# A change to a kernel

A Trainium2 kernel in raw Bass. Each change is traced through the code before it is run; then its result is given, and at the end why.

## The inputs

From the reference program:

~~~python
kernel_name = 'mk_conv_preact_d1_conv_nchw256_r4_8531d2'
_drawn_inputs = setup_inputs
def setup_inputs(seed: int=0):
    np.random.seed(seed)
    _w = jnp.asarray
    def _rec_inputs():
        import jax
        import jax.numpy as jnp
        _gk = jax.random.key(seed)
        x = -0.0003929 + 0.9999 * jax.random.normal(jax.random.fold_in(_gk, 1), (16, 64, 16, 16), jnp.float32)
        return x
    x = _rec_inputs()
    def _L0_conv_setup():
        import jax, jax.numpy as jnp
        import numpy as np
        HEADS = 8
        DIM_HEAD = 16
        key = jax.random.key(seed)
        k1, k2, k3, k4 = jax.random.split(key, 4)
        dim, hidden = (64, HEADS * DIM_HEAD)
        x = jax.random.normal(k1, (16, dim, 16, 16), dtype=jnp.float32)
        w_qkv = jax.random.normal(k2, (hidden * 3, dim), dtype=jnp.float32) * (1.0 / np.sqrt(dim))
        w_out = jax.random.normal(k3, (dim, hidden), dtype=jnp.float32) * (1.0 / np.sqrt(hidden))
        b_out = jax.random.normal(k4, (dim,), dtype=jnp.float32) * 0.01
        return {'x': x, 'w_qkv': w_qkv, 'w_out': w_out, 'b_out': b_out}
    _L0_conv_all = _L0_conv_setup()
    _L0_conv_in = {k: v for k, v in _L0_conv_all.items() if k in ('w_qkv', 'w_out', 'b_out')}
    del _L0_conv_all
    return {'x': x, 'L0_conv_w_qkv': _L0_conv_in['w_qkv'], 'L0_conv_w_out': _L0_conv_in['w_out'], 'L0_conv_b_out': _L0_conv_in['b_out']}
def setup_inputs(seed=0):
    import zlib
    import numpy as np
    out = dict(_drawn_inputs(seed))
    spreads = {}
    factors = {'L0_conv_b_out': 5.426}
    for name, (base, spread) in spreads.items():
        noise = np.random.default_rng([zlib.crc32(name.encode()), seed]).standard_normal(out[name].shape)
        drawn = base * np.exp(spread * noise) if base else spread * noise
        out[name] = jnp.asarray(drawn.astype(out[name].dtype))
    for name, factor in factors.items():
        out[name] = (out[name] * factor).astype(out[name].dtype)
    return out
~~~

## The kernel

This version passes the check below. Lines that stand in the diff are not repeated here, as marked.

~~~python
import concourse.bass as bass
# ... lines 2 to 8 stand in the diff
    BATCH, C, N = x.shape
# ... lines 10 to 44 stand in the diff
    load_of = {p: i for i, ps in enumerate(LOADS) for p in ps}
    with ExitStack() as ctx:
        def sb(name, shape, dt=F32):
            return ctx.enter_context(nc.sbuf_tensor(name, shape, dt))
        def bank(name):
            return ctx.enter_context(nc.psum_tensor(name + "_bank", [128, 512], F32))
        def sem(name):
            return ctx.enter_context(nc.semaphore(name))
# ... lines 53 to 58 stand in the diff
        scrap = sb("scrap", [128, 1])
        w_sb = sb("w_sb", [HID, 3, C])
        wq, wk, wv = (w_sb[:, i, :] for i in range(3))
        woT = sb("woT", [HID, C])
# ... lines 63 to 70 stand in the diff
        mv = sb("mv", [128, PAIRS, 2])
        gmv = sb("gmv", [128, PAIRS, 2])
        dev = sb("dev", [128, PAIRS])
        var = sb("var", [128, PAIRS])
        rstd = sb("rstd", [128, PAIRS])
        nmax = sb("nmax", [128, BATCH])
        psum_d = sb("psum_d", [128, BATCH])
        rsum = sb("rsum", [128, BATCH])
        P = sb("P", [128, BATCH, N])
# ... lines 80 to 86 stand in the diff
        k_bank = [bank("k0"), bank("k1")]
        pt_bank = [bank("pt0"), bank("pt1")]
        xt_bank = bank("xt")
# ... lines 90 to 103 stand in the diff
        gmv_done = sem("gmv_done")
        dev_done = sem("dev_done")
        var_done = sem("var_done")
        rstd_done = sem("rstd_done")
        xn_done = sem("xn_done")
        k_ps = sem("k_ps")
# ... lines 110 to 122 stand in the diff
        m_ps = sem("m_ps")
        m_done = [sem("m_done0"), sem("m_done1")]
# ... lines 125 to 130 stand in the diff
        @block.sync
        def _(sp):
            def load_x(i):
                lo, hi = LOADS[i][0], LOADS[i][-1] + 1
                sp.dma_start(x_sb[:, lo:hi, :], x_v[:, lo:hi, :]).then_inc(x_in[i], 16)
            load_x(0)
            sp.dma_start(w_sb[:, :, :], w_qkv.rearrange("(t d) c -> d t c", t=3)).then_inc(w_in, 16)
            load_x(1)
            load_x(2)
            sp.dma_start(wo[:, :], w_out).then_inc(wo_in, 16)
            load_x(3)
            for half in range(2):
                sp.dma_start(bias[C * half:C * half + C, :], b_out).then_inc(bias_in, 16)
            for p in range(PAIRS):
# ... lines 145 to 150 stand in the diff
                return nc.gpsimd.affine_select(out=tile, in_=tile, compare_op=op, fill=fill, base=base,
                                               pattern=pattern, channel_multiplier=mult)
            nc.gpsimd.memset(ident[:, :], 0.0).then_inc(step_set, 1)
            pool.wait_ge(step_set, 1)
            keep(ident[:, :], ALU.not_equal, 1.0, 0, 1, [[-1, 128]]).then_inc(ident_set, 1)
            nc.gpsimd.memset(head_mask[:, :], 1.0).then_inc(step_set, 1)
            pool.wait_ge(step_set, 2)
            keep(head_mask[:, :], ALU.is_ge, 0.0, 0, 1, [[-DH, HEADS]]).then_inc(step_set, 1)
            pool.wait_ge(step_set, 3)
            keep(head_mask[:, :], ALU.is_ge, 0.0, DH - 1, -1, [[DH, HEADS]]).then_inc(mask_set, 1)
            def inverse_std(p):
# ... lines 162 to 175 stand in the diff
        def _(act):
            act.wait_ge(zeros_set, 1)
# ... lines 178 to 192 stand in the diff
                    b = 2 * p + half
                    nc.scalar.activation(P[:, b, :], k_bank[p % 2][:, half * N:(half + 1) * N], EXP,
# ... lines 195 to 221 stand in the diff
        def _(dve):
            def moments(p):
                dve.wait_ge(x_in[load_of[p]], 16)
                nc.vector.bn_stats(stats6[:, p, :], x_sb[:, p, :]).then_inc(bn_done, 1)
            def aggregate(p):
                dve.wait_ge(bn_done, p + 1)
                nc.vector.bn_aggr(mv[:, p, :], stats6[:, p, :]).then_inc(mv_done, 1)
            def scale_means(i):
                ps = STATS[i]
                lo, hi = ps[0], ps[-1] + 1
                dve.wait_ge(gmean_ps, i + 1)
                nc.vector.scalar_tensor_tensor(gmv[:, lo:hi, :], at_bank[:, 2 * lo:2 * hi], -1.0 / PER_GROUP,
                                               eps_row[:, 0:hi - lo, :], ALU.mult, ALU.add).then_inc(gmv_done, 1)
            def deviation(i):
                ps = STATS[i]
                lo, hi = ps[0], ps[-1] + 1
                dve.wait_ge(gmv_done, i + 1)
                nc.vector.tensor_tensor(dev[:, lo:hi], mv[:, lo:hi, 0], gmv[:, lo:hi, 0],
                                        ALU.add).then_inc(dev_done, 1)
            def variance(i):
                dve.wait_ge(dev_done, i + 1)
                for p in STATS[i]:
                    nc.vector.scalar_tensor_tensor(var[:, p:p + 1], dev[:, p:p + 1], dev[:, p:p + 1], gmv[:, p, 1:2],
                                                   ALU.mult, ALU.subtract).then_inc(var_done, 1)
            def normalise(p):
                dve.wait_ge(rstd_done, p + 1)
                nc.vector.tensor_scalar(xn[:, p, :], x_sb[:, p, :], gmv[:, p, 0:1], rstd[:, p:p + 1],
                                        ALU.add, ALU.mult).then_inc(xn_done, 1)
            def maxima(p):
# ... lines 251 to 256 stand in the diff
                nc.vector.reciprocal(rsum[:, lo:hi], psum_d[:, lo:hi]).then_inc(rsum_done, 1)
            def scale_b(g):
                ps = GROUPS[g]
                n = 2 * len(ps)
# ... lines 261 to 267 stand in the diff
                half, ps = 0, GROUPS[g]
                rows = slice(C * half, C * half + C)
# ... lines 270 to 276 stand in the diff
                    dve.wait_ge(bias_in, 32)
# ... lines 278 to 284 stand in the diff
            dve.wait_ge(ident_set, 1)
            columns = ident[:, :].rearrange("p (g j) -> p g j", j=PER_GROUP)
# ... lines 287 to 297 stand in the diff
        def _(pe):
            def warm(n):
                for _ in range(n):
                    nc.tensor.matmul(y_bank[:, 0:256], zeros[:, 0:128], zeros[:, :], start=True, stop=True)
# ... lines 302 to 328 stand in the diff
                        last = nc.tensor.transpose(pt_bank[p % 2][:, c0:c0 + 128],
                                                   P[:, 2 * p + half, ch * 128:(ch + 1) * 128], ident[:, :])
# ... lines 331 to 338 stand in the diff
                    pe.wait_ge(at_done, g)
                c0 = (p - GROUPS[g][0]) * HID
                for ch in range(CH):
                    for half in range(2):
                        rows = slice(C * half, C * half + C)
# ... lines 344 to 369 stand in the diff
                pe.wait_ge(b_done, g + 1)
# ... lines 371 to 377 stand in the diff
                g = group_of[p]
                for half in range(2):
                    pe.wait_ge(m_done[half], g + 1)
                earlier = [q for q in range(p) if y_banks[q] is y_banks[p]]
                if earlier:
                    pe.wait_ge(y_done, earlier[-1] + 1)
# ... lines 384 to 390 stand in the diff
                ps = STATS[i]
                lo, hi = ps[0], ps[-1] + 1
                pe.wait_ge(mv_done, hi)
                if i == 0:
                    pe.wait_ge(same_set, 1)
                else:
                    pe.wait_ge(gmv_done, i)
                nc.tensor.matmul(at_bank[:, 2 * lo:2 * hi], same_group[:, :, :], mv[:, lo:hi, :],
                                 start=True, stop=True).then_inc(gmean_ps, 1)
                if i == 0:
                    warm(WARM[1])
            def turn_wk(_):
                pe.wait_ge(ident_set, 1)
                pe.wait_ge(w_in, 16)
                nc.tensor.transpose(pt_bank[0][0:C, 0:HID], wk, ident[:, :]).then_inc(wkT_ps, 1)
            def turn_wo(_):
# ... lines 407 to 423 stand in the diff
    import numpy as np
    import concourse.bacc as bacc
    from concourse.bass_utils import run_bass_kernel_spmd
    nc = bacc.Bacc("TRN2", target_bir_lowering=False, num_devices=1)
    batch, c, h, w = x.shape
    arrays = {
        "x": np.ascontiguousarray(x).reshape(batch, c, h * w),
        "w_qkv": np.ascontiguousarray(L0_conv_w_qkv),
        "w_out": np.ascontiguousarray(L0_conv_w_out),
        "b_out": np.ascontiguousarray(L0_conv_b_out).reshape(c, 1),
    }
    args = [nc.dram_tensor(n, a.shape, mybir.dt.from_np(a.dtype), kind="ExternalInput").ap() for n, a in arrays.items()]
    y = nc.dram_tensor("y", (batch, c, h * w), mybir.dt.float32, kind="ExternalOutput").ap()
    attention_kernel(nc, *args, y)
    r = run_bass_kernel_spmd(nc, [arrays], core_ids=[0])
    return r.results[0]["y"].reshape(batch, c, h, w)
~~~

## The check

Each version is built for the chip and then run in the instruction-level simulator with its race detector on. The run must end, and the outputs must be finite and agree with the reference within bounds. A version can fail by a data race, a semaphore race, a deadlock, NaN or inf, wrong values, a read of memory that it has not written, or a refusal by the build. The simulator fills memory that was never written with NaN and refuses most reads of bytes that still belong to an earlier tile.

## Change 1, to the kernel above

~~~diff
--- before.py
+++ after.py
@@ -2,7 +2,7 @@
 from concourse import mybir
 from contextlib import ExitStack
 def attention_kernel(nc, x, w_qkv, w_out, b_out, y):
-    F32, BF16 = mybir.dt.float32, mybir.dt.bfloat16
+    F32, F32R, BF16 = mybir.dt.float32, mybir.dt.float32r, mybir.dt.bfloat16
     ALU = mybir.AluOpType
     EXP = mybir.ActivationFunctionType.Exp
     X = mybir.AxisListType.X
@@ -10,35 +10,39 @@
     HID = w_out.shape[1]
     HEADS, DH = 8, HID // 8
     PAIRS = BATCH // 2
+    BLOCK, BLOCKS = 32, HID // 32
     CH = N // 128
     EPS = 1e-5
     PER_GROUP = 2
     STATS = [[0], [1], [2, 3], [4, 5], [6, 7]]
-    GROUPS = [[0, 1, 2, 3], [4, 5, 6, 7]]
+    GROUPS = [[0, 1], [2, 3], [4, 5], [6, 7]]
     LOADS = [[0], [1], [2, 3], [4, 5, 6, 7]]
+    WHOLE = 3
     WARM = [14, 3, 6]
     PE_ORDER = """
-        turn_wk0 group_means0 group_means1 turn_wo0 group_means2 keys0 transpose_x0 head_weights0 keys1
-        transpose_x1 keys2 transpose_p0 group_means3 transpose_x2 keys3 group_means4 transpose_p1 transpose_p2
-        transpose_x3 context0 keys4 keys5 transpose_x4 context1 transpose_p3 transpose_x5 context2 keys6
-        context3 keys7 transpose_p4 heads0 transpose_p5 transpose_p6 transpose_x6 context4 transpose_b0
-        transpose_p7 context5 transpose_x7 context6 project0 context7 outputs0 heads1 outputs1 transpose_b1
-        outputs2 project1 outputs3 outputs4 outputs5 outputs6 outputs7"""
+        turn_wk0 group_means0 turn_wo0 turn_wv0 group_means1 group_means2 transpose_x0 keys0 transpose_x1 keys1
+        transpose_x2 group_means3 keys2 transpose_p0 transpose_x3 group_means4 transpose_p1 keys3 context0
+        context1 transpose_x4 transpose_p2 values0 transpose_x5 keys4 mix0 transpose_p3 transpose_x6 keys5
+        project0 context2 transpose_x7 outputs0 context3 keys6 transpose_p4 values1 outputs1 transpose_p5 keys7
+        mix1 context4 context5 project1 transpose_p6 transpose_p7 values2 outputs2 context6 context7 mix2
+        values3 outputs3 project2 mix3 outputs4 project3 outputs5 outputs6 outputs7"""
     DVE_ORDER = """
-        zero_m0 moments0 aggregate0 moments1 scale_means0 aggregate1 deviation0 variance0 moments2 scale_means1
-        aggregate2 deviation1 moments3 variance1 aggregate3 normalise0 scale_means2 deviation2 moments4
-        variance2 normalise1 maxima0 normalise2 aggregate4 moments5 normalise3 moments6 maxima1 moments7
-        aggregate5 maxima2 scale_means3 aggregate6 deviation3 aggregate7 variance3 maxima3 scale_means4
-        normalise4 deviation4 normalise5 variance4 inverse_sums0 normalise6 maxima4 normalise7 maxima5 maxima6
-        maxima7 inverse_sums1 scale_b0 copy_m0 residual0 residual1 scale_b1 residual2 copy_m1 residual3
-        residual4 residual5 residual6 residual7"""
+        zero_m0 moments0 aggregate0 scale_means0 moments1 deviation0 aggregate1 variance0 moments2 scale_means1
+        aggregate2 moments3 normalise0 aggregate3 deviation1 moments4 variance1 scale_means2 aggregate4
+        deviation2 moments5 variance2 normalise1 maxima0 normalise2 moments6 normalise3 aggregate5 maxima1
+        split_wk0 aggregate6 moments7 scale_means3 aggregate7 deviation3 variance3 inverse_sums0 scale_means4
+        maxima2 deviation4 normalise4 split_high4 normalise5 maxima3 split_low_b4 variance4 mask_v0 split_high5
+        copy_xt5 normalise6 split_low_b5 scale_b0 maxima4 normalise7 copy_m0 split_low_b6 split_low_a6 maxima5
+        split_high7 residual0 maxima6 mask_v1 inverse_sums1 inverse_sums2 copy_pt5 maxima7 scale_b1 residual1
+        copy_m1 copy_xt7 copy_pt6 copy_pt7 inverse_sums3 mask_v2 residual2 scale_b2 mask_v3 residual3 copy_m2
+        scale_b3 residual4 copy_m3 residual5 residual6 residual7"""
     ACT_ORDER = """
-        copy_wk0 copy_wo0 copy_xt0 exps0 copy_g0 copy_xt1 exps1 copy_pt0 exps2 copy_xt2 copy_pt1 exps3 copy_pt2
-        copy_xt3 copy_xt4 exps4 copy_pt3 exps5 copy_xt5 copy_at0 exps6 copy_pt4 exps7 copy_bt0 copy_pt5 copy_xt6
-        copy_pt6 copy_pt7 copy_xt7 copy_m0 copy_at1 copy_bt1 copy_m1"""
+        copy_wk0 copy_wv0 copy_wo0 copy_wk_high0 copy_xt0 copy_xt1 exps0 split_high3 copy_xt2 exps1 copy_pt0
+        copy_xt3 copy_pt1 exps2 copy_at0 copy_xt4 copy_pt2 exps3 split_high6 copy_pt3 copy_xt6 copy_m0 exps4
+        copy_at1 exps5 copy_pt4 exps6 exps7 copy_m1 copy_at2 copy_at3 copy_m2 copy_m3"""
     POOL_ORDER = """
-        inverse_std0 mask_wo0 inverse_std1 inverse_std2 inverse_std3 inverse_std4 inverse_std5 inverse_std6
-        inverse_std7"""
+        inverse_std0 inverse_std1 inverse_std2 inverse_std3 split_low_a3 split_low_b3 inverse_std4 inverse_std5
+        split_low_a4 inverse_std6 split_low_a5 inverse_std7 split_low_b7 split_low_a7"""
     def tasks(order):
         return [(word.rstrip("0123456789"), int(word[len(word.rstrip("0123456789")):])) for word in order.split()]
     group_of = {p: g for g, ps in enumerate(GROUPS) for p in ps}
@@ -53,6 +57,7 @@
         ident = sb("ident", [128, 128])
         same_group = sb("same_group", [128, 64, 2])
         head_mask = sb("head_mask", [128, HEADS])
+        block_mask = sb("block_mask", [128, BLOCK // DH])
         eps_row = sb("eps_row", [128, 2, 2])
         neg_power = sb("neg_power", [128, 2])
         zeros = sb("zeros", [128, 256], BF16)
@@ -63,8 +68,9 @@
         wo = sb("wo", [C, HID])
         bias = sb("bias", [128, 1])
         wkT = sb("wkT", [128, 2, HID])
-        woM = sb("woM", [HID, HEADS, C])
-        G = sb("G", [128, HEADS, C])
+        wvT = sb("wvT", [128, 2, HID])
+        wk_high = sb("wk_high", [128, HID], F32R)
+        wk_low = sb("wk_low", [128, HID], F32R)
         x_sb = sb("x_sb", [128, PAIRS, N])
         xn = sb("xn", [128, PAIRS, N])
         stats6 = sb("stats6", [128, PAIRS, 6])
@@ -80,7 +86,8 @@
         PT = sb("PT", [128, PAIRS, 2, CH, HID])
         xT = sb("xT", [128, PAIRS, CH, 128])
         AT = sb("AT", [128, PAIRS, HID])
-        BT = sb("BT", [128, PAIRS, HID])
+        V = sb("V", [HID, BATCH, BLOCK])
+        parts = sb("parts", [128, PAIRS, 2, N], F32R)
         B = sb("B", [HID, PAIRS, 2, C])
         MT = sb("MT", [128, PAIRS, 2, C])
         y_sb = sb("y_sb", [128, PAIRS, N])
@@ -90,14 +97,16 @@
         at_bank = bank("at")
         chain_bank = bank("chain")
         y_bank = bank("y")
-        y_banks = [y_bank] * GROUPS[-1][0] + [k_bank[0], k_bank[1], y_bank, pt_bank[0]][0:len(GROUPS[-1])]
+        chain_banks = [chain_bank, chain_bank, chain_bank, k_bank[0]]
+        y_banks = [y_bank] * 6 + [k_bank[1], pt_bank[0]]
         x_in = [sem(f"x_in{i}") for i in range(len(LOADS))]
         w_in, wo_in, bias_in = (sem(n) for n in ("w_in", "wo_in", "bias_in"))
-        zeros_set, ident_set, same_set, small_set, mask_set, step_set, mt_zero, wk_zero = (
-            sem(n) for n in ("zeros_set", "ident_set", "same_set", "small_set", "mask_set", "step_set", "mt_zero",
-                             "wk_zero"))
-        wkT_ps, wkT_set, woT_ps, woT_set, woM_set, g_ps, g_set = (
-            sem(n) for n in ("wkT_ps", "wkT_set", "woT_ps", "woT_set", "woM_set", "g_ps", "g_set"))
+        zeros_set, ident_set, same_set, small_set, mask_set, step_set, block_set, mt_zero, pad_zero = (
+            sem(n) for n in ("zeros_set", "ident_set", "same_set", "small_set", "mask_set", "step_set", "block_set",
+                             "mt_zero",
+                             "pad_zero"))
+        wkT_ps, wkT_set, wk_high_set, wk_low_set, wvT_ps, wvT_set, woT_ps, woT_set = (
+            sem(n) for n in ("wkT_ps", "wkT_set", "wk_high_set", "wk_low_set", "wvT_ps", "wvT_set", "woT_ps", "woT_set"))
         bn_done = sem("bn_done")
         mv_done = sem("mv_done")
         gmean_ps = sem("gmean_ps")
@@ -110,13 +119,11 @@
         max_done = sem("max_done")
         exp_done = sem("exp_done")
         xt_ps = sem("xt_ps")
-        xt_done = sem("xt_done")
         pt_ps = sem("pt_ps")
-        pt_done = sem("pt_done")
         at_ps = sem("at_ps")
         at_done = sem("at_done")
-        bt_ps = sem("bt_ps")
-        bt_done = sem("bt_done")
+        v_ps = sem("v_ps")
+        v_done = sem("v_done")
         rsum_done = sem("rsum_done")
         b_ps = sem("b_ps")
         b_done = sem("b_done")
@@ -125,6 +132,15 @@
         y_ps = sem("y_ps")
         y_done = sem("y_done")
         y_out = sem("y_out")
+        SHARED = {"copy_xt": ("act", "dve"), "copy_pt": ("act", "dve"), "split_high": ("act", "dve"),
+                  "split_low_a": ("dve", "pool"), "split_low_b": ("dve", "pool")}
+        shared_done = {(task, who): sem(f"{task}_{who}") for task, pair in SHARED.items() for who in pair}
+        ORDERS = {"act": tasks(ACT_ORDER), "dve": tasks(DVE_ORDER), "pool": tasks(POOL_ORDER)}
+        def wait_shared(engine, task, i):
+            for who in SHARED[task]:
+                if (task, i) in ORDERS[who]:
+                    at = ORDERS[who].index((task, i))
+                    engine.wait_ge(shared_done[task, who], sum(t == task for t, _ in ORDERS[who][:at + 1]))
         x_v = x.rearrange("(p two) c n -> (two c) p n", two=2)
         y_v = y.rearrange("(p two) c n -> (two c) p n", two=2)
         block = ctx.enter_context(nc.Block())
@@ -145,6 +161,11 @@
                 sp.wait_ge(y_done, p + 1)
                 sp.dma_start(y_v[:, p, :], y_sb[:, p, :]).then_inc(y_out, 16)
             sp.wait_ge(y_out, 16 * PAIRS)
+        def low_part(engine, ops, p, half):
+            wait_shared(engine, "split_high", p)
+            rows, other = slice(C * half, C * half + C), slice(C * (1 - half), C * (1 - half) + C)
+            return ops.tensor_tensor(parts[other, p, half, :], xn[rows, p, :], parts[rows, p, half, :].bitcast(F32),
+                                     ALU.subtract)
         @block.gpsimd
         def _(pool):
             def keep(tile, op, fill, base, mult, pattern):
@@ -162,14 +183,16 @@
                 pool.wait_ge(var_done, p + 1)
                 nc.gpsimd.tensor_tensor(rstd[:, p:p + 1], var[:, p:p + 1], neg_power[:, 0:1],
                                         ALU.pow).then_inc(rstd_done, 1)
-            def mask_wo(_):
-                pool.wait_ge(woT_set, 1)
-                pool.wait_ge(mask_set, 1)
-                nc.gpsimd.tensor_tensor(woM[:, :, :], woT[:, :].unsqueeze(1).to_broadcast([128, HEADS, C]),
-                                        head_mask[:, :].unsqueeze(2).to_broadcast([128, HEADS, C]),
-                                        ALU.mult).then_inc(woM_set, 1)
+            def split_low(task, p, half):
+                powers = sum(t == "inverse_std" for t, _ in ORDERS["pool"][:ORDERS["pool"].index((task, p))])
+                if powers:
+                    pool.wait_ge(rstd_done, powers)
+                low_part(pool, nc.gpsimd, p, half).then_inc(shared_done[task, "pool"], 1)
+                wait_shared(pool, task, p)
             pool.wait_ge(small_set, 1)
-            run = {"inverse_std": inverse_std, "mask_wo": mask_wo}
+            run = {"inverse_std": inverse_std,
+                   "split_low_a": lambda p: split_low("split_low_a", p, 0),
+                   "split_low_b": lambda p: split_low("split_low_b", p, 1)}
             for task, i in tasks(POOL_ORDER):
                 run[task](i)
         @block.scalar
@@ -178,15 +201,21 @@
             nc.scalar.activation(scrap[:, :], zeros[:, 0:1], EXP)
             def copy_wk(_):
                 act.wait_ge(wkT_ps, 1)
-                act.wait_ge(wk_zero, 1)
+                act.wait_ge(pad_zero, 2)
                 for half in range(2):
                     nc.scalar.copy(wkT[C * half:C * half + C, half, :], pt_bank[0][0:C, 0:HID]).then_inc(wkT_set, 1)
+            def copy_wk_high(_):
+                act.wait_ge(wkT_ps, 1)
+                for half in range(2):
+                    nc.scalar.copy(wk_high[C * half:C * half + C, :], pt_bank[0][0:C, 0:HID]).then_inc(wk_high_set, 1)
+            def copy_wv(_):
+                act.wait_ge(wvT_ps, 1)
+                act.wait_ge(pad_zero, 2)
+                for half in range(2):
+                    nc.scalar.copy(wvT[C * half:C * half + C, half, :], chain_bank[0:C, 0:HID]).then_inc(wvT_set, 1)
             def copy_wo(_):
                 act.wait_ge(woT_ps, 1)
                 nc.scalar.copy(woT[:, :], pt_bank[1][:, 0:C]).then_inc(woT_set, 1)
-            def copy_g(_):
-                act.wait_ge(g_ps, 1)
-                nc.scalar.copy(G[:, :, :], chain_bank[:, :]).then_inc(g_set, 1)
             def exps(p):
                 act.wait_ge(max_done, p + 1)
                 for half in range(2):
@@ -195,27 +224,28 @@
                                          bias=nmax[:, b:b + 1], accum_out=psum_d[:, b:b + 1]).then_inc(exp_done, 1)
             def copy_pt(p):
                 act.wait_ge(pt_ps, p + 1)
-                nc.scalar.copy(PT[:, p, :, :, :], pt_bank[p % 2][:, :]).then_inc(pt_done, 1)
+                nc.scalar.copy(PT[:, p, :, :, :], pt_bank[p % 2][:, :]).then_inc(shared_done["copy_pt", "act"], 1)
             def copy_xt(p):
                 act.wait_ge(xt_ps, p + 1)
-                nc.scalar.copy(xT[:, p, :, :], xt_bank[:, 0:CH * 128]).then_inc(xt_done, 1)
+                nc.scalar.copy(xT[:, p, :, :], xt_bank[:, 0:CH * 128]).then_inc(shared_done["copy_xt", "act"], 1)
+            def split_high(p):
+                act.wait_ge(xn_done, p + 1)
+                nc.scalar.copy(parts[:, p, :, :], xn[:, p:p + 1, :].to_broadcast([128, 2, N])).then_inc(
+                    shared_done["split_high", "act"], 1)
             def copy_m(g):
                 half, ps = 1, GROUPS[g]
                 rows = slice(C * half, C * half + C)
                 act.wait_ge(m_ps, g + 1)
                 act.wait_ge(mt_zero, 1)
                 nc.scalar.copy(MT[rows, ps[0]:ps[-1] + 1, half, :],
-                               chain_bank[rows, 0:len(ps) * C]).then_inc(m_done[half], 1)
+                               chain_banks[g][rows, 0:len(ps) * C]).then_inc(m_done[half], 1)
             def copy_at(g):
                 ps = GROUPS[g]
                 act.wait_ge(at_ps, ps[-1] + 1)
                 nc.scalar.copy(AT[:, ps[0]:ps[-1] + 1, :], at_bank[:, 0:len(ps) * HID]).then_inc(at_done, 1)
-            def copy_bt(g):
-                ps = GROUPS[g]
-                act.wait_ge(bt_ps, g + 1)
-                nc.scalar.copy(BT[:, ps[0]:ps[-1] + 1, :], chain_bank[:, 0:len(ps) * HID]).then_inc(bt_done, 1)
-            run = {"copy_wk": copy_wk, "copy_wo": copy_wo, "copy_g": copy_g, "copy_xt": copy_xt, "exps": exps,
-                   "copy_pt": copy_pt, "copy_at": copy_at, "copy_bt": copy_bt, "copy_m": copy_m}
+            run = {"copy_wk": copy_wk, "copy_wk_high": copy_wk_high, "copy_wv": copy_wv, "copy_wo": copy_wo,
+                   "copy_xt": copy_xt, "split_high": split_high, "exps": exps, "copy_pt": copy_pt,
+                   "copy_at": copy_at, "copy_m": copy_m}
             for task, i in tasks(ACT_ORDER):
                 run[task](i)
         @block.vector
@@ -251,6 +281,34 @@
                 dve.wait_ge(k_ps, p + 1)
                 nc.vector.tensor_reduce(nmax[:, 2 * p:2 * p + 2], k_bank[p % 2][:, :].rearrange("d (h n) -> d h n", h=2),
                                         X, ALU.max, negate=True).then_inc(max_done, 1)
+            def copy_pt(p):
+                dve.wait_ge(pt_ps, p + 1)
+                nc.vector.tensor_copy(PT[:, p, :, :, :], pt_bank[p % 2][:, :]).then_inc(
+                    shared_done["copy_pt", "dve"], 1)
+            def copy_xt(p):
+                dve.wait_ge(xt_ps, p + 1)
+                nc.vector.tensor_copy(xT[:, p, :, :], xt_bank[:, 0:CH * 128]).then_inc(
+                    shared_done["copy_xt", "dve"], 1)
+            def split_high(p):
+                dve.wait_ge(xn_done, p + 1)
+                nc.vector.tensor_copy(parts[:, p, :, :], xn[:, p:p + 1, :].to_broadcast([128, 2, N])).then_inc(
+                    shared_done["split_high", "dve"], 1)
+            def split_low(task, p, half):
+                low_part(dve, nc.vector, p, half).then_inc(shared_done[task, "dve"], 1)
+            def split_wk(_):
+                dve.wait_ge(wk_high_set, 2)
+                for half in range(2):
+                    rows = slice(C * half, C * half + C)
+                    nc.vector.tensor_tensor(wk_low[rows, :], pt_bank[0][0:C, 0:HID], wk_high[rows, :].bitcast(F32),
+                                            ALU.subtract).then_inc(wk_low_set, 1)
+            def mask_v(g):
+                ps = GROUPS[g]
+                n = 2 * len(ps)
+                dve.wait_ge(v_ps, g + 1)
+                out = V[:, 2 * ps[0]:2 * ps[0] + n, :].rearrange("e b (h d) -> e b h d", d=DH)
+                got = chain_banks[g][:, 0:n * BLOCK].rearrange("e (b h d) -> e b h d", b=n, d=DH)
+                mask = block_mask[:, :].unsqueeze(1).unsqueeze(3).to_broadcast([128, n, BLOCK // DH, DH])
+                nc.vector.tensor_tensor(out, got, mask, ALU.mult).then_inc(v_done, 1)
             def inverse_sums(g):
                 lo, hi = 2 * GROUPS[g][0], 2 * GROUPS[g][-1] + 2
                 dve.wait_ge(exp_done, hi)
@@ -261,7 +319,7 @@
                 dve.wait_ge(b_ps, g + 1)
                 dve.wait_ge(rsum_done, g + 1)
                 nc.vector.tensor_tensor(B[:, ps[0]:ps[-1] + 1, :, :].rearrange("d p h o -> d (p h) o"),
-                                        chain_bank[:, 0:n * C].rearrange("d (b o) -> d b o", b=n),
+                                        chain_banks[g][:, 0:n * C].rearrange("d (b o) -> d b o", b=n),
                                         rsum[:, 2 * ps[0]:2 * ps[0] + n].unsqueeze(2).to_broadcast([128, n, C]),
                                         ALU.mult).then_inc(b_done, 1)
             def copy_m(g):
@@ -270,7 +328,7 @@
                 dve.wait_ge(m_ps, g + 1)
                 dve.wait_ge(mt_zero, 1)
                 nc.vector.tensor_copy(MT[rows, ps[0]:ps[-1] + 1, half, :],
-                                      chain_bank[rows, 0:len(ps) * C]).then_inc(m_done[half], 1)
+                                      chain_banks[g][rows, 0:len(ps) * C]).then_inc(m_done[half], 1)
             def residual(p):
                 dve.wait_ge(y_ps, p + 1)
                 if p == 0:
@@ -278,7 +336,8 @@
                 nc.vector.scalar_tensor_tensor(y_sb[:, p, :], y_banks[p][:, 0:N], bias[:, :], x_sb[:, p, :],
                                                ALU.add, ALU.add).then_inc(y_done, 1)
             nc.vector.memset(zeros[:, :], 0.0).then_inc(zeros_set, 1)
-            nc.vector.memset(wkT[:, :, :], 0.0).then_inc(wk_zero, 1)
+            nc.vector.memset(wkT[:, :, :], 0.0).then_inc(pad_zero, 1)
+            nc.vector.memset(wvT[:, :, :], 0.0).then_inc(pad_zero, 1)
             nc.vector.memset(neg_power[:, :], -0.5).then_inc(small_set, 1)
             nc.vector.memset(eps_row[:, :, 0], 0.0).then_inc(small_set, 1)
             nc.vector.memset(eps_row[:, :, 1], -EPS).then_inc(small_set, 1)
@@ -287,11 +346,18 @@
             nc.vector.tensor_tensor(same_group[:, :, :], columns[:, :, 0:1].to_broadcast([128, 64, PER_GROUP]),
                                     columns[:, :, 1:2].to_broadcast([128, 64, PER_GROUP]), ALU.add).then_inc(same_set, 1)
             dve.wait_ge(small_set, 3)
+            dve.wait_ge(mask_set, 1)
+            nc.vector.tensor_reduce(block_mask[:, :], head_mask[:, :].rearrange("e (q h) -> e h q", h=BLOCK // DH), X,
+                                    ALU.add).then_inc(block_set, 1)
+            dve.wait_ge(block_set, 1)
             def zero_m(_):
                 nc.vector.memset(MT[:, :, :, :], 0.0).then_inc(mt_zero, 1)
             run = {"zero_m": zero_m, "moments": moments, "aggregate": aggregate, "scale_means": scale_means,
                    "deviation": deviation, "variance": variance, "normalise": normalise, "maxima": maxima,
-                   "inverse_sums": inverse_sums, "scale_b": scale_b, "copy_m": copy_m, "residual": residual}
+                   "inverse_sums": inverse_sums, "scale_b": scale_b, "copy_m": copy_m, "residual": residual,
+                   "copy_pt": copy_pt, "copy_xt": copy_xt, "split_high": split_high, "split_wk": split_wk,
+                   "split_low_a": lambda p: split_low("split_low_a", p, 0),
+                   "split_low_b": lambda p: split_low("split_low_b", p, 1), "mask_v": mask_v}
             for task, i in tasks(DVE_ORDER):
                 run[task](i)
         @block.tensor
@@ -302,27 +368,40 @@
             def transpose_x(p):
                 pe.wait_ge(xn_done, p + 1)
                 if p >= 1:
-                    pe.wait_ge(xt_done, p)
+                    wait_shared(pe, "copy_xt", p - 1)
                 for ch in range(CH):
                     last = nc.tensor.transpose(xt_bank[:, ch * 128:(ch + 1) * 128],
                                                xn[:, p, ch * 128:(ch + 1) * 128], ident[:, :])
                 last.then_inc(xt_ps, 1)
             def keys(p):
-                pe.wait_ge(xn_done, p + 1)
-                if p == 0:
-                    pe.wait_ge(wkT_set, 2)
                 if p >= 2:
                     pe.wait_ge(exp_done, 2 * (p - 1))
-                for half in range(2):
-                    last = nc.tensor.matmul(k_bank[p % 2][:, half * N:(half + 1) * N], wkT[:, half, :], xn[:, p, :],
-                                            start=True, stop=True)
+                if p < WHOLE:
+                    pe.wait_ge(xn_done, p + 1)
+                    if p == 0:
+                        pe.wait_ge(wkT_set, 2)
+                    passes = [(wkT, xn)]
+                else:
+                    wait_shared(pe, "split_low_a", p)
+                    wait_shared(pe, "split_low_b", p)
+                    if p == WHOLE:
+                        pe.wait_ge(wk_low_set, 2)
+                    passes = [(wk_high, parts), (wk_low, parts)]
+                for half in range(2):
+                    for i, (weights, moving) in enumerate(passes):
+                        last = nc.tensor.matmul(k_bank[p % 2][:, half * N:(half + 1) * N],
+                                                weights[:, half, :] if p < WHOLE else weights[:, :],
+                                                moving[:, p, :] if p < WHOLE else moving[:, p, half, :],
+                                                start=(i == 0), stop=(i == len(passes) - 1))
                 last.then_inc(k_ps, 1)
             def transpose_p(p):
                 pe.wait_ge(exp_done, 2 * p + 2)
+                if p == 0:
+                    pe.wait_ge(wk_low_set, 2)
                 if p == 1:
                     pe.wait_ge(woT_set, 1)
                 if p >= 2:
-                    pe.wait_ge(pt_done, p - 1)
+                    wait_shared(pe, "copy_pt", p - 2)
                 for half in range(2):
                     for ch in range(CH):
                         c0 = (half * CH + ch) * 128
@@ -331,8 +410,8 @@
                 last.then_inc(pt_ps, 1)
             def context(p):
                 g = group_of[p]
-                pe.wait_ge(pt_done, p + 1)
-                pe.wait_ge(xt_done, p + 1)
+                wait_shared(pe, "copy_pt", p)
+                wait_shared(pe, "copy_xt", p)
                 if p == 0:
                     pe.wait_ge(gmv_done, len(STATS))
                 elif p == GROUPS[g][0]:
@@ -344,26 +423,33 @@
                         last = nc.tensor.matmul(at_bank[rows, c0:c0 + HID], xT[:, p, ch, rows], PT[:, p, half, ch, :],
                                                 start=(ch == 0), stop=(ch == CH - 1))
                 last.then_inc(at_ps, 1)
-            def heads(g):
+            def values(g):
                 ps = GROUPS[g]
                 pe.wait_ge(at_done, g + 1)
                 if g == 0:
-                    pe.wait_ge(g_set, 1)
-                else:
+                    pe.wait_ge(wvT_set, 2)
+                if g and chain_banks[g] is chain_banks[g - 1]:
                     for half in range(2):
                         pe.wait_ge(m_done[half], g)
-                out = chain_bank[:, 0:len(ps) * HID].rearrange("o (p d) -> o p d", p=len(ps))
-                for h in range(HEADS):
-                    for half in range(2):
-                        rows = slice(C * half, C * half + C)
-                        last = nc.tensor.matmul(out[rows, :, h * DH:(h + 1) * DH], G[rows, h, :],
-                                                AT[rows, ps[0]:ps[-1] + 1, h * DH:(h + 1) * DH],
+                if chain_banks[g] in k_bank:
+                    pe.wait_ge(exp_done, BATCH)
+                out = chain_banks[g][:, 0:2 * len(ps) * BLOCK].rearrange("e (p h d) -> e p h d", h=2, d=BLOCK)
+                for half in range(2):
+                    for q in range(BLOCKS):
+                        rows = slice(BLOCK * q, BLOCK * q + BLOCK)
+                        last = nc.tensor.matmul(out[rows, :, half, :], wvT[:, half, rows],
+                                                AT[:, ps[0]:ps[-1] + 1, rows], start=True, stop=True)
+                last.then_inc(v_ps, 1)
+            def mix(g):
+                ps = GROUPS[g]
+                pe.wait_ge(v_done, g + 1)
+                if g == 0:
+                    pe.wait_ge(woT_set, 1)
+                for i, b in enumerate(range(2 * ps[0], 2 * ps[-1] + 2)):
+                    for q in range(BLOCKS):
+                        rows = slice(BLOCK * q, BLOCK * q + BLOCK)
+                        last = nc.tensor.matmul(chain_banks[g][rows, i * C:i * C + C], V[rows, b, :], woT[rows, :],
                                                 start=True, stop=True)
-                last.then_inc(bt_ps, 1)
-            def transpose_b(g):
-                pe.wait_ge(bt_done, g + 1)
-                for i, p in enumerate(GROUPS[g]):
-                    last = nc.tensor.transpose(chain_bank[:, i * 128:(i + 1) * 128], BT[:, p, :], ident[:, :])
                 last.then_inc(b_ps, 1)
             def project(g):
                 ps = GROUPS[g]
@@ -371,7 +457,7 @@
                 if g == 0:
                     pe.wait_ge(w_in, 16)
                 for half in range(2):
-                    last = nc.tensor.matmul(chain_bank[C * half:C * half + C, 0:len(ps) * C], wq,
+                    last = nc.tensor.matmul(chain_banks[g][C * half:C * half + C, 0:len(ps) * C], wq,
                                             B[:, ps[0]:ps[-1] + 1, half, :], start=True, stop=True)
                 last.then_inc(m_ps, 1)
             def outputs(p):
@@ -384,7 +470,8 @@
                 if y_banks[p] in k_bank:
                     pe.wait_ge(exp_done, BATCH)
                 if y_banks[p] in pt_bank:
-                    pe.wait_ge(pt_done, PAIRS)
+                    wait_shared(pe, "copy_pt", PAIRS - 2)
+                    wait_shared(pe, "copy_pt", PAIRS - 1)
                 nc.tensor.matmul(y_banks[p][:, 0:N], MT[:, p, :, :], xn[:, p, :],
                                  start=True, stop=True).then_inc(y_ps, 1)
             def group_means(i):
@@ -407,17 +494,14 @@
                 pe.wait_ge(wo_in, 16)
                 nc.tensor.transpose(pt_bank[1][:, 0:C], wo[:, :], ident[0:C, 0:C]).then_inc(woT_ps, 1)
                 warm(WARM[2])
-            def head_weights(_):
-                pe.wait_ge(woM_set, 1)
-                for half in range(2):
-                    last = nc.tensor.matmul(chain_bank[C * half:C * half + C, :], wv, woM[:, :, :],
-                                            start=True, stop=True)
-                last.then_inc(g_ps, 1)
+            def turn_wv(_):
+                pe.wait_ge(w_in, 16)
+                nc.tensor.transpose(chain_bank[0:C, 0:HID], wv, ident[:, :]).then_inc(wvT_ps, 1)
             pe.wait_ge(zeros_set, 1)
             warm(WARM[0])
-            run = {"turn_wk": turn_wk, "turn_wo": turn_wo, "group_means": group_means, "head_weights": head_weights,
+            run = {"turn_wk": turn_wk, "turn_wo": turn_wo, "group_means": group_means, "turn_wv": turn_wv,
                    "keys": keys, "transpose_x": transpose_x, "transpose_p": transpose_p, "context": context,
-                   "heads": heads, "transpose_b": transpose_b, "project": project, "outputs": outputs}
+                   "values": values, "mix": mix, "project": project, "outputs": outputs}
             for task, i in tasks(PE_ORDER):
                 run[task](i)
 def kernel(x, L0_conv_w_qkv, L0_conv_w_out, L0_conv_b_out):
~~~

### Trace

1. Hunks in order.
- Constants: `F32R`; `BLOCK, BLOCKS` = 32, 4; `GROUPS` of two pairs; `WHOLE = 3`; four new orders.
- SBUF: adds `block_mask`, `wvT`, `wk_high`, `wk_low`, `V`, `parts`; drops `woM`, `G`, `BT`.
- PSUM: `chain_banks[3]` is `k_bank[0]`; `y_banks[6]` is `k_bank[1]`, `y_banks[7]` is `pt_bank[0]`.
- Semaphores: `xt_done`, `pt_done` give way to `shared_done` and `wait_shared`; new `pad_zero`, `block_set`, `wk_high_set`, `wk_low_set`, `wvT_*`, `v_*`.
- `low_part`; pool `split_low`; ACT `copy_wk_high`, `copy_wv`, `split_high`; DVE copies, `split_wk`, `mask_v`.
- PE: split `keys`, `values`, `mix`, `turn_wv`; `heads`, `transpose_b`, `head_weights` go with their waits on `g_set`, `bt_done`, `woM_set`.

2. Space. `parts` adds 8·2·256·4 = 16 KiB and `V` 2 KiB; `G`, `woM`, `BT` free 8 KiB. Growth is small and no bank is added.

3. Shared counts. `copy_xt`: ACT 0,1,2,3,4,6; DVE 5,7. `copy_pt`: ACT 0 to 4; DVE 5,6,7. `split_high`: ACT 3,6; DVE 4,5,7. `split_low_a`: pool 3,4,5,7; DVE 6. `split_low_b`: pool 3,7; DVE 4,5,6. Every needed index has one owner. For `copy_xt6` the wait is ACT count 6. Each semaphore has one incrementing engine.

4. Can the four orders deadlock?
- `keys3` needs pool `split_low_b3`, which needs ACT `split_high3` (after `exps0`, needing `normalise3`). ACT `copy_xt2` and `exps1` follow and need `transpose_x2` and `maxima1`, both ahead.
- `transpose_p0` waits `wk_low_set` 2; `split_wk0` needs only `copy_wk_high0`.
- `context0` waits `gmv_done` 5; `scale_means4` needs `group_means4`, ahead of `keys3`.
- Pool `split_low_a4` waits DVE `split_high4`; DVE `normalise5` needs `inverse_std5`, earlier on pool. `normalise6` needs `inverse_std6`, after `split_low_a4`, already free.
- ACT `split_high6` needs `normalise6`, behind DVE `mask_v0` (`values0`) and `copy_xt5` (`transpose_x5`, needing `copy_xt4`). These PE tasks precede `keys4`.
- `keys5` needs `exps3`, `split_low_a5`, `split_low_b5`; `transpose_x7` needs `normalise7` and ACT `copy_xt6`; `keys6` needs DVE `split_low_a6`, after `copy_m0` (`project0`, earlier).
- `values1` needs ACT `copy_at1`, behind `exps4`, which needs `maxima4`. `keys7` needs pool `split_low_a7`, needing DVE `split_high7`, ahead of `residual0`.
- DVE `inverse_sums2` needs `exps5`; `copy_pt5` needs `transpose_p5`, ahead of `keys7`; `maxima7` then `scale_b1` (`mix1`). `context5` needs `copy_pt5`. ACT `exps7` precedes `copy_m1`, and `values2` waits for it. No cycle turns up.

5. `pt_bank[0]`, early. ACT reads it in `copy_wk` and `copy_wk_high`, DVE in `split_wk` after `dve.wait_ge(wk_high_set, 2)`. Does DVE overlap `copy_wk`'s reads? The Trainium skill, "PSUM — Partial Sum Buffer", calls the ScalarE queue strict FIFO, and `copy_wk0` is three tasks ahead of the incrementing copies. PE overwrites only after `pe.wait_ge(wk_low_set, 2)`.

6. `chain_bank`. `turn_wv` writes, `copy_wv` reads, `values(0)` waits `wvT_set` 2. Then `mask_v` (`v_ps`), `mix` (`v_done`), `scale_b` (`b_ps`), `project` (`b_done`), `copy_m` (`m_ps`). For g = 1, 2 `values` waits `m_done[half]` g. The two `copy_m` read partitions 0–63 and 64–127, different quadrants. For g = 3, `k_bank[0]` waits `exp_done` 16; its last DVE reader `maxima6` is ahead of `exps6` through `max_done`.

7. Do `mix`'s row tiles collide? With q = 0..3, `V[rows, b, :]` and `woT[rows, :]` start at partition 32q and the output at partitions 32q of one bank. The Trainium skill, "PSUM — Partial Sum Buffer", says different row tiles may not write one bank together without synchronisation, and measured the error for one bank × quadrant. Here each row tile writes its own quadrant, and successive i on the same quadrant use the same row tile. Still to be weighed: `project` (full rows) is separated by `b_done`, `values` by `v_done`. A detector working per whole bank would flag this, so a risk stays. Base partition 96 is a legal tile position (0/32/64/96).

8. `at_bank`, `xt_bank`, `y_banks`. `context` of the first pair of groups 1 to 3 waits `at_done` g. `transpose_x(p)` waits the copy of p−1 on its owner. `outputs7` on `pt_bank[0]` waits `copy_pt` 6 and 7; `outputs6` waits `exp_done` 16; outputs 1–5 wait `y_done`.

9. `parts`. `split_high` writes both halves on all partitions; `low_part` overwrites `parts[other, p, half, :]` after `wait_shared(engine, "split_high", p)`, also on DVE itself. Half 0 writes rows 64–127 of half 0 and reads rows 0–63; half 1 is the mirror, so the two do not overlap. `xn[p]` is ordered through `split_high`'s `xn_done` wait. Both SBUF inputs start on the same partition, as the compiler demands; the output sits 64 partitions away. For pool, cores own fixed 16-partition slices, and whether a `tensor_tensor` may write shifted partitions the Trainium skill does not say; this is an open build risk.

10. Values of the split keys. For half 0 the moving operand is [high; low] of batch 0 and `wk_high` holds the same block twice, so the two passes sum (high+low)·(wk_high+wk_low). Half 1 is [low; high] of batch 1. Flags: half 0 starts, accumulates and ends before half 1's start clears the bank's bits; the data remains. In `split_wk` one input is PSUM, the other SBUF at rows 0 or 64. Rules for compute writes of `F32R` are not stated in the Trainium skill; operands go in as a matched `F32R` pair.

11. Values path. `values` gives out[e, p, h, d] = Σ_c wvT[c, e]·AT[c, p, d] within block q; the zeroed half of `wvT` selects the batch. Column order (p h d) matches `mask_v`'s b = 2p+h, 128 columns. `block_mask[e, h]` sums `head_mask` over q, giving 1 where head(e) mod 2 = h, so only same-head products survive. `mix` yields out[32q+d, o] = Σ_e V[e, d]·woT[e, o], 4·64 = 256 columns, the layout `scale_b` reads with `rsum` per partition d. The old path held the same product, and no scale constant is removed in the diff. `V`, `wvT`, `block_mask` are fully written before their reads (`v_done`, `wvT_set`, `block_set`).

12. Neighbours on the same engine. `block_mask` reduce waits `mask_set` and is followed by `block_set`. `scale_b` keeps `rsum_done` g+1; `inverse_sums` run 0..3 in order. Pool waits `rstd_done` before, and its own count after, each `split_low`. `pad_zero` and `wk_low_set` are waited at their full count of 2, as is `wvT_set`.

13. Weighing. No certain fault appears. Possible ones, by the order met: a build refusal of the `F32R` writes or the partition-shifted pool write; a bank conflict reported in `mix`. The riskiest new access is PE reusing `k_bank[0]` for group 3, closed by `pe.wait_ge(exp_done, BATCH)`, with `pt_bank[0]` closed by `pe.wait_ge(wk_low_set, 2)`. The forecast is a pass.

Verdict before the run: it passes the check (chance of passing: 66 in 100).

### Result

The version passed the check.

## Why change 1 passed

A near version failed with a data race:

~~~text
RaceCondition: Serialization hazard (Pool instruction with Q7 core 4 writing SBUF partitions 64-79 then Pool instruction with Q7 core 0 writing SBUF partitions 64-79): the earlier instruction is Pool instruction #18 and engine Pool is only synchronized with Pool instructions through #17 when the current instruction issues; two Q7 cores both reading, or both writing, the same 16 SBUF partitions at the same time can corrupt data and hang the Pool engine (seen on trn2 hardware). Make the Pool engine wait for the earlier instruction's completion before it issues the current one.
Earlier instruction:
[cut]
~~~

From that version to this one:

~~~diff
--- before.py
+++ after.py
@@ -185,4 +185,7 @@
                                         ALU.pow).then_inc(rstd_done, 1)
             def split_low(task, p, half):
+                powers = sum(t == "inverse_std" for t, _ in ORDERS["pool"][:ORDERS["pool"].index((task, p))])
+                if powers:
+                    pool.wait_ge(rstd_done, powers)
                 low_part(pool, nc.gpsimd, p, half).then_inc(shared_done[task, "pool"], 1)
                 wait_shared(pool, task, p)
~~~

The weak place is the Pool queue, where `inverse_std` and `split_low` alternate. The deciding rule comes from the message: two Q7 cores may not both write, or both read, the same 16 partitions at once, even in different tensors.

`inverse_std` writes `rstd[:, p:p + 1]` from partition 0, so core 4 writes partitions 64-79. In `split_low_a`, `low_part` writes `parts[other, p, half, :]` from partition 64. Cores are counted from the operand's start, so core 0 writes 64-79. The Trainium skill, "GPSIMD Engine Reference", says consecutive Pool instructions are no barrier between cores.

`split_low_a3` is already ordered: `split_high3` waits `xn_done` 4, and `normalise3` waits `rstd_done` 4. `split_low_a4` is not. It waits `split_high4`, which follows `normalise4` (`rstd_done` 5, through `inverse_std4`) and precedes `normalise5`. `inverse_std5` stays unordered. The message does not name the pair; #18 is likely `inverse_std5` and #17 `inverse_std4`. `inverse_std6` before `split_low_a5` has the same gap (not run separately).

`pool.wait_ge(rstd_done, powers)`, absent in the near version, closes both: `powers` is 6 for `split_low_a4` and 7 for `split_low_a5`. The other direction, a split followed by another Pool instruction, is held in both versions by `wait_shared(pool, task, p)`.

The trace in hindsight. Step 12 held the deciding fact, that Pool waits `rstd_done` before each `split_low`, but never said what the wait prevents. Step 13 named `k_bank[0]` as the riskiest access instead.

Step 9 is false in "cores own fixed 16-partition slices": cores count from the operand's start partition, so core 0 writes 64-79 in `split_low_a`. That error hid the hazard.

The result settles three doubts for the check: the build accepts the `F32R` writes (step 10) and the shifted Pool write (step 9), and the detector does not flag `mix` (step 7, whose "detector working per whole bank" was a guess). How `mix`'s row tiles sharing one bank behave on a chip was not run.

To carry over. When a change adds a Pool instruction whose operand starts at another partition than its Pool neighbours' operands, count the Q7 cores from each operand's start. Check that a wait, direct or through another engine, or an explicit drain covers the completion of every earlier Pool instruction in which a different core reads the same 16 partitions that this one reads, or writes the same 16 that this one writes, even in another tensor.
